# A change to a kernel

A Trainium2 kernel in raw Bass. Each change is traced through the code before it is run; then its result is given, and at the end why.

## The inputs

From the reference program:

~~~python
kernel_name = 'mk_flamingo_gated_d1_seqx_r4_92b591'
~~~

The reference program's inputs, by name, type and shape:

~~~text
x: float32 [8, 100, 1024]
ctx_4096: float32 [8, 361, 1024]
g_xattn: float32 [1]
g_ffn: float32 [1]
L0_ffn_W_gate: float32 [1024, 8]
L0_ffn_b_gate: float32 [8]
L0_ffn_W_e: float32 [8, 1024, 1024]
L0_ffn_b_e: float32 [8, 1024]
~~~

## The kernel

This version passes the check below. Parts that the changes do not touch are left out, as marked.

~~~python
from contextlib import ExitStack
import concourse.bass as bass
from concourse import mybir
F32 = mybir.dt.float32
F32R = mybir.dt.float32r
F16 = mybir.dt.float16
I32 = mybir.dt.int32
ALU = mybir.AluOpType
ACT = mybir.ActivationFunctionType
AX = mybir.AxisListType
P = 128
EPS = 1e-5
TOP_K = 2
STATIC_TILES = 2
FAR = 1000
def gated_block(nc, x, ctx_kv, g_xattn, g_ffn, w_gate, b_gate, w_e, b_e, out):
    B, Q, D = x.shape
    KV = ctx_kv.shape[1]
    E = w_gate.shape[1]
    H = w_e.shape[2]
    KD = D // P
    HB = H // 2
    N_TOK = B * Q
    KV_T = [(a, min(P, KV - a)) for a in range(0, KV, P)]
    LAST = len(KV_T) - 1
    MAX_TILES = -(-N_TOK // P)
    OVER = MAX_TILES - STATIC_TILES
    COLS = E * MAX_TILES
    assert out.shape[0] == N_TOK + P and H == D and E == KD and B % 2 == 0 and E % 2 == 0
    assert N_TOK < FAR
    es = ExitStack()
    with es:
        def sb(name, shape, dt=F32, stack=es):
            return stack.enter_context(nc.sbuf_tensor(name, shape, dt))
        def sem(name):
            return es.enter_context(nc.semaphore(name))
        hn_rows = nc.dram_tensor("hn_rows", [N_TOK + P, D], F32, kind="Internal").ap()
        ident = sb("ident", [P, P])
        before = sb("before", [Q, Q], F16)
        ones = sb("ones", [Q, Q], F16)
# ... lines 41 to 44 left out
        tok_far = sb("tok_far", [Q, B])
        spare_row = sb("spare_row", [P, 1])
        used_shift = sb("used_shift", [P, 1])
        seed_bits = sb("seed_bits", [Q, B + 1], I32)
# ... lines 49 to 51 left out
        gx = sb("gx", [P, 1])
        gf = sb("gf", [P, 1])
        tgx = sb("tgx", [P, 1])
        tgf = sb("tgf", [P, 1])
# ... lines 56 to 61 stand in the diff
        wl = [sb("wl0", [P, KD, H], F32R), None]
        att = ExitStack()
        ctx_t = [sb(f"ctx{p}", [P, len(KV_T), D], stack=att) for p in range(2)]
        ctx_h = sb("ctx_h", [P, len(KV_T), D], F32R, stack=att)
        ctx_l = sb("ctx_l", [P, len(KV_T), D], F32R, stack=att)
        kT = sb("kT", [P, KD, KV], stack=att)
        x_all = sb("x_all", [Q, B, D], stack=att)
        normed = sb("normed", [Q, D], stack=att)
        qT = sb("qT", [P, KD, Q], stack=att)
        probs = sb("probs", [Q, KV], stack=att)
        probsT_h = sb("probsT_h", [P, len(KV_T), Q], F32R, stack=att)
        probsT_l = sb("probsT_l", [P, len(KV_T), Q], F32R, stack=att)
        hnT = sb("hnT", [P, KD, Q], stack=att)
        stats = sb("stats", [Q, B + 1, 2, 6], stack=att)
        mean_var = sb("mean_var", [Q, B + 1, 2], stack=att)
        var_eps = sb("var_eps", [Q, B + 1], stack=att)
        neg_half = sb("neg_half", [Q, B + 1], stack=att)
        half_bits = sb("half_bits", [Q, B + 1], I32, stack=att)
        guess = [sb(f"guess{j}", [Q, B + 1], stack=att) for j in range(NEWTON)]
        guess_sq = sb("guess_sq", [Q, B + 1], stack=att)
        inv_std = sb("inv_std", [Q, B + 1], stack=att)
        shift = sb("shift", [Q, B + 1], stack=att)
# ... lines 84 to 93 left out
        chosen_sum = sb("chosen_sum", [Q, E], F16, stack=att)
        slot_of = sb("slot_of", [Q, E], stack=att)
        picked = sb("picked", [Q, TOP_K, E], stack=att)
        slot_i = sb("slot_i", [Q, TOP_K], I32, stack=att)
        slot_col_i = sb("slot_col_i", [Q, TOP_K], I32, stack=att)
        slot_row_i = sb("slot_row_i", [Q, TOP_K], I32, stack=att)
# ... lines 100 to 103 left out
        slot_acc = sb("slot_acc", [P, COLS], stack=att)
        used = sb("used", [P, COLS], stack=att)
        over_f = sb("over_f", [1, E], stack=att)
        over_i = sb("over_i", [1, E], I32, stack=att)
        over_e = sb("over_e", [1, E], stack=att)
# ... lines 109 to 119 stand in the diff
        xl_over = sb("xl_over", [P, KD, P], F32R)
        bias = sb("bias", [P, H])
        ps = [es.enter_context(nc.psum_tensor(f"ps{j}", [P, 2 * 512], F32)) for j in range(4)]
        turn_bank = [ps[j // 2][:, 512 * (j % 2):512 * (j % 2) + 512] for j in range(4)]
        score_ps = ps[2][0:Q, 0:KV]
        rank_ps = ps[2][0:Q, 368:368 + E]
        count_ps = ps[2][0:Q, 384:384 + E]
        probsT_ps = ps[2][:, 512:512 + len(KV_T) * Q]
# ... lines 128 to 134 stand in the diff
        s_tanh = sem("tanh_ready")
        s_tgf = sem("tgf_half_ready")
        s_zero = sem("spare_rows_zeroed")
        s_x0 = sem("x0_loaded")
# ... lines 139 to 160 left out
        s_h = sem("h_ready")
# ... lines 162 to 164 left out
        s_hnstore = sem("hn_stored")
        s_wh = sem("w_high_ready")
        s_wl = sem("w_low_ready")
        s_wl0 = sem("w_low_ready_first")
        s_wfree = sem("w_used")
# ... lines 170 to 172 left out
        s_sum = sem("chosen_summed")
        s_slot = sem("slot_step")
        s_tok_col = sem("tok_col_ready")
        s_slots_ps = sem("slots_ready")
        s_acc = sem("slots_added")
        s_count = sem("counts_ready")
        s_last = sem("table_step")
# ... lines 180 to 185 stand in the diff
        s_xh = [sem(f"x_high_ready{t}") for t in range(2)]
        s_xl = [sem(f"x_low_ready{t}") for t in range(2)]
        s_mm0 = sem("tile0_multiplied")
        s_yev = [sem(f"y_evacuated{t}") for t in range(2)]
        s_y = sem("y_ready")
        s_added = sem("y_added")
# ... lines 192 to 200 left out
        def wait_apart(eng, semaphore, value):
            if not isinstance(value, int):
                value = eng.to_reg(value)
            eng.wait_ge(s_const, 1)
            eng.wait_ge(semaphore, value)
        def of_batch(tile, b):
# ... lines 207 to 212 stand in the diff
        def stage1(eng, step):
            for s in range(3):
                step(s, s % 2)
            with eng.Fori(1, B // 2 - 1) as i:
                step(2 * i + 1, 1)
                step(2 * i + 2, 0)
            for s in range(B - 1, B + 3):
                step(s, s % 2)
        def parts(s):
            if not isinstance(s, int):
                return True, True, True, True
            return s < B, 1 <= s <= B, 2 <= s <= B + 1, s >= 3
        def stage3(eng, expert):
            expert(0, 0, False)
            expert(1, 1, False)
            with eng.Fori(1, E // 2 - 1) as i:
# ... lines 229 to 234 left out
        def group(s, g):
            if not isinstance(s, int):
                return GROUPS * s - 4 + g
            before_s = sum(NEW * (c < B) + 2 * (2 <= c <= B + 1) for c in range(s))
            return before_s + (g if s < B else g - NEW)
        def group_bank(s, g):
            return turn_bank[(group(s, g) if isinstance(s, int) else g) % 4]
        def evacuated(s, g):
            if not isinstance(s, int):
# ... lines 244 to 247 left out
        def _(sp):
# ... lines 249 to 253 left out
            def load_context(b, p):
                sp.dma_start(ctx_t[p][:, 0:LAST, :],
                             ctx_kv[b, 0:P * LAST, :].rearrange("(a p) d -> p a d", p=P)).then_inc(s_ctx[p], 16)
                first, rows = KV_T[LAST]
                sp.dma_start(ctx_t[p][0:rows, LAST, :], ctx_kv[b, first:KV, :]).then_inc(s_ctx[p], 16)
# ... lines 259 to 263 left out
            first, rows = KV_T[LAST]
            for half, cols in enumerate((slice(0, D // 2), slice(D // 2, D))):
                sp.dma_start(ctx_t[0][:, 0:LAST, cols], ctx_kv[0, 0:first, cols].rearrange("(a p) d -> p a d", p=P)
                             ).then_inc(s_ctx0[half], 16)
                sp.dma_start(ctx_t[0][0:rows, LAST, cols], ctx_kv[0, first:KV, cols]).then_inc(s_ctx0[half], 16)
            sp.dma_start(x_all[:, 1:B, :], x[1:B, :, :].rearrange("b q d -> q b d")).then_inc(s_x, 16)
            load_context(1, 1)
            load_parameters()
            for k in range(KD):
                if k == KD - 1:
                    sp.wait_ge(s_zero, 32)
                load_weights(0, k, s_raw0)
            def step(s, p):
                if isinstance(s, int) and (s == 0 or s > B - 2):
# ... lines 278 to 282 left out
            for k in range(KD):
                sp.wait_ge(s_wl0, k + 1)
                load_weights(1, k, s_raw[k])
            for t in range(2):
                sp.wait_ge(s_gath[t], 16)
            sp.wait_ge(s_table, 1)
# ... lines 289 to 298 left out
                weights_of(2 * i + 1, 1)
            weights_of(E - 2, 0)
            sp.wait_ge(s_yev[1], E - 1)
            load_bias(E - 1)
# ... lines 303 to 308 stand in the diff
                if not isinstance(n, int) or n >= 4:
                    pe.wait_ge(s_evac[g % 2], evacuated(s, g) - 2)
                at = 0
                for rows, src in blocks:
                    mm = nc.tensor.transpose(bank[:, at:at + rows], src, ident[0:rows, 0:rows])
                    at += rows
                mm.then_inc(s_turned, 1)
            def step(s, p):
                has_a, has_b, has_c, has_d = parts(s)
                def turn_context(groups):
                    for g in groups:
                        turn(s, g, [(rows, ctx_t[p][0:rows, a, g * P:(g + 1) * P])
                                    for a, (_, rows) in enumerate(KV_T)])
                if has_a:
                    if isinstance(s, int) and s == 0:
# ... lines 324 to 330 left out
                if has_b:
# ... lines 332 to 334 left out
                    for a, (first, rows) in enumerate(KV_T):
                        mm = nc.tensor.transpose(probsT_ps[0:rows, a * Q:(a + 1) * Q],
                                                 probs[:, first:first + rows], ident[0:Q, 0:Q])
                    mm.then_inc(s_pT, 1)
                if has_d:
                    pe.wait_ge(s_chosen, s - 2)
                    if not isinstance(s, int) or s > 3:
                        pe.wait_ge(s_sum, s - 3)
                    nc.tensor.matmul(rank_ps, before[:, :], chosen[:, :], start=True, stop=False)
                    nc.tensor.matmul(rank_ps, ones[:, :], chosen_sum[:, :], start=False, stop=True).then_inc(s_rank, 1)
# ... lines 345 to 349 left out
                if has_b:
                    after(pe, s_h, s - 1)
                    pe.wait_ge(s_pTl, s)
                    pe.wait_ge(s_cl, s)
                    for n in range(2):
                        cols = slice(n * 512, (n + 1) * 512)
                        for a, (_, rows) in enumerate(KV_T):
                            products = ((probsT_h, ctx_h), (probsT_h, ctx_l), (probsT_l, ctx_h))
                            for c, (weights, values) in enumerate(products):
                                mm = nc.tensor.matmul(att_ps[:, cols], weights[0:rows, a, :], values[0:rows, a, cols],
                                                      start=(a == 0 and c == 0), stop=(a == LAST and c == 2))
                    mm.then_inc(s_att, 1)
                if has_c:
# ... lines 363 to 374 stand in the diff
                for k in range(KD):
                    if has_a:
                        mm = nc.tensor.matmul(score_ps, qT[:, k, :], kT[:, k, :], start=(k == 0), stop=(k == KD - 1))
                        if k == KD - 1:
                            mm.then_inc(s_scores, 1)
                    if has_c and k == 2:
# ... lines 381 to 383 left out
                        if has_d:
                            pe.wait_ge(s_acc, s - 2)
                        for j in range(KD):
# ... lines 387 to 411 stand in the diff
                def turn_over(j):
                    pe.wait_ge(o_gath, 16 * (over_before + j) + 16)
                    turn_rows(over_rows).then_inc(o_xT, 1)
                def multiplover_rows(j):
                    n = over_before + j
                    pe.wait_ge(o_xl, n + 1)
                    pe.wait_ge(o_yev, n + 1)
                    for k in range(KD):
                        mm = multiply(xh_over, xl_over, p, k, over_ps)
# ... lines 421 to 434 stand in the diff
                    mm = multiply(xh[0], xl[0], p, k, y_ps[0])
                mm.then_inc(s_mm0, 1)
                with pe.If(over > 0):
                    multiplover_rows(0)
                    with pe.If(over > 1):
                        with pe.Fori(1, OVER) as j:
                            with pe.If(over > j):
# ... lines 442 to 445 left out
                pe.wait_ge(s_xl[1], e + 1)
                after(pe, s_yev[1], e)
                for k in range(KD):
                    multiply(xh[1], xl[1], p, k, y_ps[1]).then_inc(s_wfree, 1)
# ... lines 450 to 456 stand in the diff
            def normalise(b, column, done_sem):
                nc.scalar.activation(normed[:, :], of_batch(x_all, b), ACT.Identity, bias=shift[:, bass.ds(column, 1)],
                                     scale=inv_std[:, bass.ds(column, 1)]).then_inc(done_sem, 1)
            def split_high(k, dst):
                nc.scalar.activation(at_k(dst, k), at_k(raw, k), ACT.Copy).then_inc(s_wh, 1)
# ... lines 462 to 467 stand in the diff
                nc.scalar.activation(tgf[:, :], gf[:, :], ACT.Tanh).then_inc(s_tanh, 1)
                act.wait_ge(s_tanh, 2)
                nc.scalar.mul(tgf_half[:, :], tgf[:, :], 1.0 / TOP_K).then_inc(s_tgf, 1)
            def step(s, p):
                has_a, has_b, has_c, _ = parts(s)
                if has_a and not (isinstance(s, int) and s == 0):
                    turned(s, 2, kT[:, 2, :], KV)
                if has_a:
                    act.wait_ge(s_xln, 1 if isinstance(s, int) and s == 0 else 2)
                    if not isinstance(s, int) or s >= 3:
                        act.wait_ge(s_turned, group(s - 1, NEW + 1) + 1)
                        act.wait_ge(s_hnstore, 16 * (s - 2))
# ... lines 480 to 482 left out
                    for g in range(0 if isinstance(s, int) and s == 0 else 4, KD - 2, 2):
                        turned(s, g, kT[:, g, :], KV)
                if has_b:
                    act.wait_ge(s_pT, s)
                    rows = KV_T[LAST][1]
                    nc.scalar.activation(probsT_h[:, 0:LAST, :].rearrange("p a q -> p (a q)"),
                                         probsT_ps[:, 0:LAST * Q], ACT.Copy)
                    nc.scalar.activation(probsT_h[0:rows, LAST, :], probsT_ps[0:rows, LAST * Q:(LAST + 1) * Q],
                                         ACT.Copy).then_inc(s_pTh, 1)
# ... lines 492 to 494 left out
                if has_c:
                    act.wait_ge(s_hln, s - 1)
                    if has_a:
                        act.wait_ge(s_turned, group(s, KD + 1) + 1)
                    else:
# ... lines 500 to 505 stand in the diff
                    for a, (_, rows) in enumerate(KV_T):
                        nc.scalar.activation(ctx_h[0:rows, a, :], ctx_t[p][0:rows, a, :], ACT.Copy).then_inc(s_ch, 1)
                if isinstance(s, int) and s == 0:
                    parameters()
                if has_b:
                    act.wait_ge(s_raw0, 16 * KD)
                    split_high(s - 1, wh[0])
                if not isinstance(s, int) or s + 1 < B:
                    turned(s + 1, 0, kT[:, 0, :], KV)
                if has_a:
                    act.wait_ge(s_negmax, s + 1)
                    after(act, s_coef, s)
                    nc.scalar.activation(probs[:, :], score_ps, ACT.Exp, bias=neg_max[:, :],
                                         accum_out=prob_sum[:, :]).then_inc(s_probs, 1)
            stage1(act, step)
# ... lines 521 to 535 stand in the diff
                        act.wait_ge(s_wfree, KD * (e - 2) + k + 1)
                    act.wait_ge(s_raw[k], 16 * e)
                    split_high(k, wh[p])
            def expert(e, p, last):
                over = act.value_load(tile_table[0:1, 0, bass.ds(e, 1)], min_val=0, max_val=OVER)
                over_before = act.value_load(tile_table[0:1, 1, bass.ds(e, 1)], min_val=0, max_val=OVER * E)
                def split_over(j):
                    act.wait_ge(o_xT, over_before + j + 1)
                    split_rows(xh_over).then_inc(o_xh, 1)
                if not last:
                    weights(e + 1, 1 - p, range(0, 2))
                split_tile(e, 1)
                if not last:
                    weights(e + 1, 1 - p, range(2, 5))
                with act.If(over > 0):
                    split_over(0)
                if not last:
                    weights(e + 1, 1 - p, range(5, KD))
                with act.If(over > 1):
                    with act.Fori(1, OVER) as j:
                        with act.If(over > j):
                            act.wait_ge(o_mm, over_before + j)
                            split_over(j)
                    act.nop()
# ... lines 560 to 566 stand in the diff
            def measure(b, column):
                rows = of_batch(x_all, b)
                for half in range(2):
                    last = nc.vector.bn_stats(stats[:, column, half, :], rows[:, half * 512:(half + 1) * 512])
                return last
# ... lines 572 to 580 left out
            def newton(link, j, cols):
                r0 = guess[j][:, cols]
                r1 = guess[j + 1][:, cols] if j + 1 < NEWTON else inv_std[:, cols]
                link(nc.vector.tensor_tensor(guess_sq[:, cols], r0, r0, ALU.mult))
                link(nc.vector.tensor_tensor(guess_sq[:, cols], guess_sq[:, cols], neg_half[:, cols], ALU.mult))
                link(nc.vector.scalar_tensor_tensor(out=r1, in0=guess_sq[:, cols], scalar=1.5, in1=r0,
                                                    op0=ALU.add, op1=ALU.mult))
            def norm_and_choose(call, measured=None, cols=None, chosen_batch=None):
                made = [0]
                link = norm_link(call, made)
                choice = chosen_batch is not None
                if measured is not None:
                    link(measured, True)
                if choice:
                    dve.wait_ge(s_logit_ps, chosen_batch + 1)
                    last = nc.vector.tensor_tensor(logit[:, :], logit_ps, bg[0:Q, :], ALU.add)
                    other = logit[:, :].unsqueeze(1).to_broadcast([Q, E, E])
                    own = logit[:, :].unsqueeze(2).to_broadcast([Q, E, E])
                if cols is not None:
# ... lines 600 to 605 left out
                if cols is not None:
                    last = nc.vector.tensor_scalar(var_eps[:, cols], mean_var[:, cols, 1], EPS, None, ALU.add)
                link(last)
                if choice:
                    last = nc.vector.tensor_tensor(tied[:, :, :], tied[:, :, :], lower_e[:, :, :], ALU.mult)
                if cols is not None:
                    nc.vector.tensor_scalar(neg_half[:, cols], var_eps[:, cols], -0.5, None, ALU.mult)
                    last = nc.vector.tensor_scalar(half_bits[:, cols], var_eps[:, cols].bitcast(I32), 1, -1,
                                                   ALU.logical_shift_right, ALU.bitwise_xor)
                link(last, True)
                if cols is not None:
                    last = nc.vector.tensor_tensor(guess[0][:, cols].bitcast(I32), half_bits[:, cols],
                                                   seed_bits[:, cols], ALU.add)
                if choice:
                    last = nc.vector.tensor_tensor(above[:, :, :], above[:, :, :], tied[:, :, :], ALU.add)
                link(last)
                if choice:
                    last = nc.vector.tensor_reduce(place[:, :], above[:, :, :], AX.X, ALU.add)
                if cols is not None:
# ... lines 625 to 627 left out
                if choice:
                    nc.vector.tensor_scalar(chosen[:, :], place[:, :], float(TOP_K), None, ALU.is_lt).then_inc(s_chosen, 1)
                    nc.vector.tensor_tensor(onehot[:, :, :], place[:, :].unsqueeze(1).to_broadcast([Q, TOP_K, E]),
                                            choice_no[:, :, :], ALU.is_equal).then_inc(s_chosen_own, 1)
                if cols is not None:
                    for j in range(1, NEWTON - 1):
                        newton(link, j, cols)
                    assert made[0] == NORM_STEPS - 3
            def finish_norm(call, cols, ready):
                newton(norm_link(call, [NORM_STEPS - 3]), NEWTON - 1, cols)
                nc.vector.scalar_tensor_tensor(out=shift[:, cols], in0=mean_var[:, cols, 0], scalar=-1.0,
                                               in1=inv_std[:, cols], op0=ALU.mult, op1=ALU.mult).then_inc(ready, 1)
            def locate(b):
# ... lines 641 to 647 left out
                link(nc.vector.tensor_tensor(slot_of[:, :], rank_ps, expert_base[:, :], ALU.add))
                dve.wait_ge(s_chosen_own, b + 1)
                link(nc.vector.tensor_tensor(picked[:, :, :], slot_of[:, :].unsqueeze(1).to_broadcast([Q, TOP_K, E]),
                                             onehot[:, :, :], ALU.mult))
                with nc.allow_low_precision(reason="whole numbers below 2**13"):
                    link(nc.vector.tensor_reduce(slot_i[:, :], picked[:, :, :], AX.X, ALU.add))
# ... lines 654 to 657 left out
                assert made[0] == SLOT_STEPS
                for c in range(TOP_K):
                    nc.vector.tensor_scalar(at_row[:, c, :], iota_slot[:, :], slot_row[:, c:c + 1], None, ALU.is_equal)
                    last = nc.vector.tensor_scalar(tok_col[:, c, :], iota_col[:, :], slot_col[:, c:c + 1],
                                                   tok_far[:, bass.ds(b, 1)], ALU.is_equal, ALU.mult)
                last.then_inc(s_tok_col, 1)
                nc.vector.tensor_tensor(chosen_sum[:, :], chosen_sum[:, :], chosen[:, :], ALU.add).then_inc(s_sum, 1)
            def add_slots(b):
# ... lines 666 to 671 stand in the diff
            dve.wait_ge(s_const, 1)
            dve.wait_ge(s_x0, 16)
            norm_and_choose(0, measure(0, 0), slice(0, 1))
            finish_norm(0, slice(0, 1), s_xln)
# ... lines 676 to 681 stand in the diff
                if has_a:
                    for g in range(1, KD - 4, 2):
                        turned(s, g, kT[:, g, :], KV)
                if isinstance(s, int) and s == 1:
                    cols = slice(x_early.start, x_early.stop)
                    norm_and_choose(1, x_measured[0], cols)
                    finish_norm(1, cols, s_xln)
                elif not isinstance(s, int) or 2 <= s <= B + 1:
                    if has_d:
                        wait_apart(dve, s_hn, s - 2)
                    finish_norm(s, columns(s - 1), s_hln)
                if has_a:
                    turned(s, KD - 3, kT[:, KD - 3, :], KV)
                if has_b:
                    dve.wait_ge(s_pTh, s)
                    rows = KV_T[LAST][1]
                    nc.vector.tensor_tensor(probsT_l[:, 0:LAST, :].rearrange("p a q -> p (a q)"), probsT_ps[:, 0:LAST * Q],
                                            probsT_h[:, 0:LAST, :].rearrange("p a q -> p (a q)"), ALU.subtract)
                    nc.vector.tensor_tensor(probsT_l[0:rows, LAST, :], probsT_ps[0:rows, LAST * Q:(LAST + 1) * Q],
                                            probsT_h[0:rows, LAST, :], ALU.subtract).then_inc(s_pTl, 1)
# ... lines 702 to 704 left out
                if has_b:
# ... lines 706 to 709 left out
                    nc.vector.tensor_tensor(coef[:, :], inv_sum[:, :], tgx[0:Q, :], ALU.mult).then_inc(s_coef, 1)
                if isinstance(s, int) and s == 0:
                    dve.wait_ge(s_x, 16)
                    for b in x_early:
                        x_measured[0] = measure(b, b)
                if isinstance(s, int) and s == 1:
                    for b in x_late:
                        measure(b, b)
                if has_d:
                    locate(s - 3)
                if has_b:
                    dve.wait_ge(s_coef, s)
                    dve.wait_ge(s_att, s)
# ... lines 723 to 735 stand in the diff
                    dve.wait_ge(s_scores, s + 1)
                    after(dve, s_probs, s)
                    nc.vector.tensor_reduce(neg_max[:, :], score_ps, AX.X, ALU.max, negate=True).then_inc(s_negmax, 1)
            def split_low(e, k, p):
                dve.wait_ge(s_wh, KD * (e + 1) + k + 1)
                nc.vector.tensor_tensor(at_k(wl[p], k), at_k(raw, k), at_k(wh[p], k), ALU.subtract).then_inc(s_wl, 1)
# ... lines 742 to 747 left out
            dve.wait_ge(s_acc, B)
            link(nc.vector.tensor_scalar(used[:, :], slot_acc[:, :], 0.0, used_shift[:, 0:1], ALU.is_lt, ALU.mult))
            nc.vector.scalar_tensor_tensor(out=slot_token[:, :], in0=slot_acc[:, :], scalar=spare_row[:, 0:1],
                                           in1=used[:, :], op0=ALU.add, op1=ALU.add).then_inc(s_slot_token, 1)
            dve.wait_ge(s_count, 1)
            link(nc.vector.tensor_scalar(over_f[:, :], count_ps[0:1, :], float(-STATIC_TILES * P + P - 1), 0.0,
                                         ALU.add, ALU.max))
# ... lines 755 to 757 left out
            link(nc.vector.tensor_tensor(over_m[:, :, :], lower_e[0:1, :, :],
                                         over_e[:, :].unsqueeze(1).to_broadcast([1, E, E]), ALU.mult))
            link(nc.vector.tensor_reduce(over_b[:, :], over_m[:, :, :], AX.X, ALU.add))
            nc.vector.tensor_copy(tile_table[:, 1, :], over_b[:, :]).then_inc(s_table, 1)
            dve.wait_ge(s_hstore, 16 * B)
# ... lines 763 to 774 stand in the diff
            def finish(banks, dst, evacuated_sem, n, ready):
                nc.vector.tensor_tensor(dst[:, :], banks[:, :], bias[:, :], ALU.add).then_inc(evacuated_sem, 1)
                dve.wait_ge(evacuated_sem, n)
                nc.vector.tensor_scalar(dst[:, :], dst[:, :], 0.0, tgf_half[:, 0:1], ALU.max, ALU.mult
                                        ).then_inc(ready, 1)
            def evacuate(e, t):
                if t == 0:
                    dve.wait_ge(s_mm0, e + 1)
                else:
                    dve.wait_ge(s_wfree, KD * e + KD)
                dve.wait_ge(s_bias, 16 * e + 16)
                if not (isinstance(e, int) and e == 0 and t == 0):
                    dve.wait_ge(s_added, 16 * (2 * e + t))
                finish(y_ps[t], y, s_yev[t], e + 1, s_y)
            def expert(e, p, last):
                over = dve.value_load(tile_table[0:1, 0, bass.ds(e, 1)], min_val=0, max_val=OVER)
                over_before = dve.value_load(tile_table[0:1, 1, bass.ds(e, 1)], min_val=0, max_val=OVER * E)
                def split_over(j):
                    dve.wait_ge(o_xh, over_before + j + 1)
                    split_rows(xl_over, xh_over).then_inc(o_xl, 1)
                def evacuate_over(j):
                    n = over_before + j
                    dve.wait_ge(o_mm, n + 1)
                    finish(over_ps, over_rows, o_yev, n + 2, o_y)
                if not last:
                    weights(e + 1, 1 - p, range(0, 2))
                split_tile(e, 1)
                if not last:
                    weights(e + 1, 1 - p, range(2, 5))
                with dve.If(over > 0):
                    split_over(0)
                evacuate(e, 0)
                if not last:
                    weights(e + 1, 1 - p, range(5, KD))
                with dve.If(over > 0):
                    evacuate_over(0)
                    with dve.If(over > 1):
                        with dve.Fori(1, OVER) as j:
                            with dve.If(over > j):
                                split_over(j)
                                evacuate_over(j)
                        dve.nop()
                    dve.nop()
# ... lines 818 to 824 stand in the diff
            made = [0]
            def link(ins):
                made[0] += 1
# ... lines 828 to 830 left out
            link(g.memset(ident[:, :], 0.0))
# ... lines 832 to 834 left out
            link(g.iota(seed_bits[:, :], [[0, B + 1]], base=SEED_BITS, channel_multiplier=0))
            link(g.memset(ones[:, :], 1.0))
            link(g.memset(chosen_sum[:, :], 0.0))
            link(g.memset(slot_acc[:, :], 0.0))
# ... lines 839 to 842 left out
            link(g.iota(expert_base[:, :], [[MAX_TILES * P, E]], base=0, channel_multiplier=0,
                        allow_small_or_imprecise_dtypes=True))
            link(g.iota(tok_far[:, :], [[Q, B]], base=-FAR, channel_multiplier=1, allow_small_or_imprecise_dtypes=True))
            link(g.iota(spare_row[:, :], [[0, 1]], base=N_TOK, channel_multiplier=1, allow_small_or_imprecise_dtypes=True))
            link(g.iota(used_shift[:, :], [[0, 1]], base=FAR - N_TOK, channel_multiplier=-1,
                        allow_small_or_imprecise_dtypes=True))
            pool.wait_ge(s_const0, made[0])
            link(g.affine_select(out=ident[:, :], in_=ident[:, :], compare_op=ALU.not_equal, fill=1.0, base=0,
# ... lines 851 to 853 left out
            link(g.affine_select(out=lower_e[:, :, :], in_=lower_e[:, :, :], compare_op=ALU.is_gt, fill=0.0, base=0,
                                 pattern=[[1, E], [-1, E]], channel_multiplier=0))
            pool.wait_ge(s_const0, made[0])
# ... lines 857 to 862 stand in the diff
                    wait_apart(pool, s_hn, s - 1)
                    g.dma_start(hn_rows[bass.ds((s - 2) * Q, Q), :], normed[:, :]).then_inc(s_hnstore, 16)
# ... lines 865 to 870 stand in the diff
                        last = g.tensor_tensor(ctx_l[0:rows, a, :], ctx_t[p][0:rows, a, :], ctx_h[0:rows, a, :],
                                               ALU.subtract)
                    last.then_inc(s_cl, 1)
                if has_b:
                    pool.wait_ge(s_wh, s)
                    g.tensor_tensor(at_k(wl[0], s - 1), at_k(raw, s - 1), at_k(wh[0], s - 1),
                                    ALU.subtract).then_inc(s_wl0, 1)
            stage1(pool, step)
            pool.wait_ge(s_slot_token, 1)
# ... lines 880 to 896 stand in the diff
            def add_tile(e, t, p):
                pool.wait_ge(s_y, 2 * e + t + 1)
                if not (isinstance(e, int) and e == 0 and t == 0):
                    wait_apart(pool, s_added, 16 * (2 * e + t))
                add_rows(y, idx_now[:, 2 * p + t:2 * p + t + 1], s_added)
            def expert(e, p, last):
                over = pool.value_load(tile_table[0:1, 0, bass.ds(e, 1)], min_val=0, max_val=OVER)
                over_before = pool.value_load(tile_table[0:1, 1, bass.ds(e, 1)], min_val=0, max_val=OVER * E)
                idx = idx_now[:, 2 * STATIC_TILES:2 * STATIC_TILES + 1]
                def gather_over(j):
                    g.tensor_copy(idx, slot_token[:, bass.ds(e * MAX_TILES + STATIC_TILES + j, 1)]).then_inc(o_idx, 1)
                    wait_apart(pool, o_idx, over_before + j + 1)
                    gather(over_rows, idx, o_gath)
                def add_over(j):
                    n = over_before + j
                    wait_apart(pool, o_y, n + 1)
                    add_rows(over_rows, idx, o_added)
                    wait_apart(pool, o_added, 16 * n + 16)
                with pool.If(over > 0):
                    gather_over(0)
                if not last:
                    gather_tile(e + 1, 0, 1 - p)
                    gather_tile(e + 1, 1, 1 - p)
                add_tile(e, 0, p)
                with pool.If(over > 0):
                    wait_apart(pool, s_added, 32 * e + 16)
                    add_over(0)
                    with pool.If(over > 1):
                        with pool.Fori(1, OVER) as j:
                            with pool.If(over > j):
                                gather_over(j)
                                add_over(j)
# ... lines 929 to 935 stand in the diff
            pool.wait_ge(s_added, 16 * 2 * E)
NEWTON = 3
SEED_BITS = 0x5F3759DF + 1
NORM_STEPS = 5 + 3 * NEWTON
SLOT_STEPS = 5
_INS = ["x", "ctx_4096", "g_xattn", "g_ffn", "L0_ffn_W_gate", "L0_ffn_b_gate", "L0_ffn_W_e", "L0_ffn_b_e"]
def kernel(**inputs):
# ... lines 943 to 947 left out
    for name in _INS:
        a = np.ascontiguousarray(inputs[name])
        arrays[f"in_{name}"] = a
        args.append(nc.dram_tensor(f"in_{name}", a.shape, mybir.dt.from_np(a.dtype), kind="ExternalInput").ap())
# ... lines 952 to 956 left out
~~~

## The check

Each version is built for the chip and then run in the instruction-level simulator with its race detector on. The run must end, and the outputs must be finite and agree with the reference within bounds. A version can fail by a data race, a semaphore race, a deadlock, NaN or inf, wrong values, a read of memory that it has not written, or a refusal by the build. The simulator fills memory that was never written with NaN and refuses most reads of bytes that still belong to an earlier tile.

## Change 1, to the kernel above

~~~diff
--- before.py
+++ after.py
@@ -56,6 +56,8 @@
         tgf_half = sb("tgf_half", [P, 1])
         tile_table = sb("tile_table", [1, 2, E], I32)
         slot_token = sb("slot_token", [P, COLS], I32)
+        early_flag = sb("early_flag", [1, 1], I32)
+        early_token = sb("early_token", [P, 1], I32)
         idx_now = sb("idx_now", [P, 2 * STATIC_TILES + 1], I32)
         raw = sb("raw", [P, KD, H])
         wh = [sb("wh0", [P, KD, H], F32R), None]
@@ -109,11 +111,16 @@
         over_m = sb("over_m", [1, E, E], stack=att)
         over_b = sb("over_b", [1, E], stack=att)
         att.close()
+        xg, xh, xl = [], [], []
+        xg.append(sb("xg0", [P, D]))
+        xh.append(sb("xh0", [P, KD, P], F32R))
+        xl.append(sb("xl0", [P, KD, P], F32R))
+        assert 3 * D <= len(KV_T) * D
         wh[1] = sb("wh1", [P, KD, H], F32R)
         wl[1] = sb("wl1", [P, KD, H], F32R)
-        xg = [sb(f"xg{t}", [P, D]) for t in range(2)]
-        xh = [sb(f"xh{t}", [P, KD, P], F32R) for t in range(2)]
-        xl = [sb(f"xl{t}", [P, KD, P], F32R) for t in range(2)]
+        xg.append(sb("xg1", [P, D]))
+        xh.append(sb("xh1", [P, KD, P], F32R))
+        xl.append(sb("xl1", [P, KD, P], F32R))
         y = sb("y", [P, H])
         over_rows = sb("over_rows", [P, D])
         xh_over = sb("xh_over", [P, KD, P], F32R)
@@ -128,7 +135,8 @@
         logit_ps = ps[2][0:Q, 840:840 + E]
         slot_ps = ps[2][:, 864:864 + COLS]
         att_ps = ps[3][0:Q, 0:D]
-        xT_ps, over_ps, *y_ps = ps
+        xT_ps, over_ps = ps[0], ps[1]
+        y_ps = (ps[3], ps[2])
         s_params = sem("params_loaded")
         s_const0 = sem("const_filled")
         s_const = sem("const_ready")
@@ -180,6 +188,9 @@
         s_table = sem("tile_table_ready")
         s_slot_token = sem("slot_token_ready")
         s_bias = sem("bias_loaded")
+        s_early_count = sem("early_count_ready")
+        s_early_step = sem("early_step")
+        s_early = sem("early_flag_ready")
         s_idx = sem("idx_staged")
         s_gath = [sem(f"gathered{t}") for t in range(2)]
         s_xT = [sem(f"x_turned{t}") for t in range(2)]
@@ -207,6 +218,10 @@
             return tile[:, bass.ds(b, 1), :].rearrange("q a n -> q (a n)")
         def at_k(tile, k):
             return tile[:, bass.ds(k, 1), :].rearrange("p a n -> p (a n)")
+        EARLY_K = 3
+        def load_early(eng):
+            eng.wait_ge(s_early, 1)
+            return eng.value_load(early_flag[0:1, 0:1], min_val=0, max_val=1)
         def after(eng, semaphore, value):
             if not (isinstance(value, int) and value == 0):
                 eng.wait_ge(semaphore, value)
@@ -303,6 +318,29 @@
         @block.tensor
         def _(pe):
             pe.wait_ge(s_const, 1)
+            early = []
+            def turn_rows(rows):
+                for k in range(KD):
+                    mm = nc.tensor.transpose(xT_ps[:, k * P:(k + 1) * P], rows[:, k * P:(k + 1) * P], ident[:, :])
+                return mm
+            def turn_tile(e, t):
+                pe.wait_ge(s_gath[t], 16 * e + 16)
+                turn_rows(xg[t]).then_inc(s_xT[t], 1)
+            def multiply(high, low, p, k, into):
+                products = ((high, wh[p]), (high, wl[p]), (low, wh[p]))
+                for c, (rows, weights) in enumerate(products):
+                    for n in range(2):
+                        mm = nc.tensor.matmul(into[:, n * HB:(n + 1) * HB], rows[:, k, :],
+                                              weights[:, k, n * HB:(n + 1) * HB],
+                                              start=(k == 0 and c == 0), stop=(k == KD - 1 and c == 2))
+                return mm
+            def multiply_early(ks):
+                with pe.If(early[0] > 0):
+                    pe.wait_ge(s_xl[0], 1)
+                    pe.wait_ge(s_h, B)
+                    for k in ks:
+                        pe.wait_ge(s_wl0, k + 1)
+                        multiply(xh[0], xl[0], 0, k, y_ps[0])
             def turn(s, g, blocks):
                 bank = group_bank(s, g)
                 n = group(s, g)
@@ -363,12 +401,17 @@
                     pe.wait_ge(s_hn, s - 1)
                     for g in range(2):
                         turn(s, NEW + g, [(Q, normed[:, k * P:(k + 1) * P]) for k in range(4 * g, 4 * g + 4)])
+                if isinstance(s, int) and s == B + 2:
+                    multiply_early(range(1, EARLY_K))
                 if has_d:
                     pe.wait_ge(s_tok_col, s - 2)
                     for c in range(TOP_K):
                         mm = nc.tensor.matmul(slot_ps, at_row[:, c, :], tok_col[:, c, :], start=(c == 0),
                                               stop=(c == TOP_K - 1))
                     mm.then_inc(s_slots_ps, 1)
+                if isinstance(s, int) and s == B:
+                    pe.wait_ge(s_sum, B - 2)
+                    nc.tensor.matmul(count_ps, ones[:, :], chosen_sum[:, :], start=True, stop=True).then_inc(s_early_count, 1)
                 if has_a:
                     pe.wait_ge(s_evac[0], evacuated(s, KD))
                     pe.wait_ge(s_evac[1], evacuated(s, KD + 1))
@@ -387,25 +430,16 @@
                             mm = nc.tensor.matmul(logit_ps, hnT[:, j, :], wg[:, j, :], start=(j == 0),
                                                   stop=(j == KD - 1))
                         mm.then_inc(s_logit_ps, 1)
+                if isinstance(s, int) and s == B:
+                    early.append(load_early(pe))
+                    with pe.If(early[0] > 0):
+                        turn_tile(0, 0)
+                if isinstance(s, int) and s == B + 1:
+                    multiply_early(range(0, 1))
             stage1(pe, step)
             pe.wait_ge(s_sum, B)
             pe.wait_ge(s_acc, B)
             nc.tensor.matmul(count_ps, ones[:, :], chosen_sum[:, :], start=True, stop=True).then_inc(s_count, 1)
-            def turn_rows(rows):
-                for k in range(KD):
-                    mm = nc.tensor.transpose(xT_ps[:, k * P:(k + 1) * P], rows[:, k * P:(k + 1) * P], ident[:, :])
-                return mm
-            def turn_tile(e, t):
-                pe.wait_ge(s_gath[t], 16 * e + 16)
-                turn_rows(xg[t]).then_inc(s_xT[t], 1)
-            def multiply(high, low, p, k, into):
-                products = ((high, wh[p]), (high, wl[p]), (low, wh[p]))
-                for c, (rows, weights) in enumerate(products):
-                    for n in range(2):
-                        mm = nc.tensor.matmul(into[:, n * HB:(n + 1) * HB], rows[:, k, :],
-                                              weights[:, k, n * HB:(n + 1) * HB],
-                                              start=(k == 0 and c == 0), stop=(k == KD - 1 and c == 2))
-                return mm
             def expert(e, p, last):
                 over = pe.value_load(tile_table[0:1, 0, bass.ds(e, 1)], min_val=0, max_val=OVER)
                 over_before = pe.value_load(tile_table[0:1, 1, bass.ds(e, 1)], min_val=0, max_val=OVER * E)
@@ -421,14 +455,20 @@
                     mm.then_inc(o_mm, 1)
                 pe.wait_ge(s_xl[0], e + 1)
                 after(pe, s_yev[0], e)
+                first = isinstance(e, int) and e == 0
                 for k in range(KD):
-                    if k == 1:
+                    if k == (5 if first else 1):
                         turn_tile(e, 1)
-                    if k == 5:
+                    if k == (7 if first else 5):
                         with pe.If(over > 0):
                             wait_apart(pe, s_xl[1], e + 1)
                             turn_over(0)
-                    if isinstance(e, int) and e == 0:
+                    if first and k < EARLY_K:
+                        with pe.If(early[0] < 1):
+                            pe.wait_ge(s_wl0, k + 1)
+                            multiply(xh[0], xl[0], p, k, y_ps[0])
+                        continue
+                    if first:
                         pe.wait_ge(s_wl0, k + 1)
                     else:
                         pe.wait_ge(s_wl, KD * (e - 1) + k + 1)
@@ -450,7 +490,8 @@
                     if k == KD // 2 and not last:
                         turn_tile(e + 1, 0)
             pe.wait_ge(s_table, 1)
-            turn_tile(0, 0)
+            with pe.If(early[0] < 1):
+                turn_tile(0, 0)
             stage3(pe, expert)
         @block.scalar
         def _(act):
@@ -462,6 +503,16 @@
             def turned(s, g, dst, cols):
                 act.wait_ge(s_turned, group(s, g) + 1)
                 nc.scalar.activation(dst, group_bank(s, g)[:, 0:cols], ACT.Copy).then_inc(s_evac[0], 1)
+            def split_rows(high):
+                return nc.scalar.activation(high[:, :, :].rearrange("p k m -> p (k m)"), xT_ps[:, :], ACT.Copy)
+            def split_tile(e, t):
+                act.wait_ge(s_xT[t], e + 1)
+                if t == 0:
+                    after(act, s_mm0, e)
+                else:
+                    after(act, s_wfree, KD * e)
+                split_rows(xh[t]).then_inc(s_xh[t], 1)
+            early = []
             def parameters():
                 act.wait_ge(s_params, 64)
                 nc.scalar.activation(tgx[:, :], gx[:, :], ACT.Tanh).then_inc(s_tanh, 1)
@@ -500,6 +551,10 @@
                         act.wait_ge(s_turned, group(s - 1, NEW + 1) + 1)
                         act.wait_ge(s_hnstore, 16 * (s - 2))
                     normalise(s - 2, B, s_hn)
+                    if isinstance(s, int) and s == B + 1:
+                        early.append(load_early(act))
+                        with act.If(early[0] > 0):
+                            split_tile(0, 0)
                     turned(s, NEW, hnT[:, 0:4, :].rearrange("p k q -> p (k q)"), 4 * Q)
                 if has_a:
                     after(act, s_att, s)
@@ -521,15 +576,6 @@
             act.wait_ge(s_slot_token, 1)
             act.wait_ge(s_hstore, 16 * B)
             act.wait_ge(s_hnstore, 16 * B)
-            def split_rows(high):
-                return nc.scalar.activation(high[:, :, :].rearrange("p k m -> p (k m)"), xT_ps[:, :], ACT.Copy)
-            def split_tile(e, t):
-                act.wait_ge(s_xT[t], e + 1)
-                if t == 0:
-                    after(act, s_mm0, e)
-                else:
-                    after(act, s_wfree, KD * e)
-                split_rows(xh[t]).then_inc(s_xh[t], 1)
             def weights(e, p, ks):
                 for k in ks:
                     if not (isinstance(e, int) and e == 1):
@@ -560,7 +606,8 @@
                 if not last:
                     split_tile(e + 1, 0)
             act.wait_ge(s_table, 1)
-            split_tile(0, 0)
+            with act.If(early[0] < 1):
+                split_tile(0, 0)
             stage3(act, expert)
         @block.vector
         def _(dve):
@@ -666,6 +713,16 @@
                 dve.wait_ge(s_slots_ps, b + 1)
                 after(dve, s_acc, b)
                 nc.vector.tensor_tensor(slot_acc[:, :], slot_acc[:, :], slot_ps, ALU.add).then_inc(s_acc, 1)
+            def start_early():
+                dve.wait_ge(s_acc, B - 2)
+                nc.vector.tensor_scalar(used[:, 0:1], slot_acc[:, 0:1], 0.0, used_shift[:, 0:1], ALU.is_lt,
+                                        ALU.mult).then_inc(s_early_step, 1)
+                dve.wait_ge(s_early_step, 1)
+                nc.vector.scalar_tensor_tensor(out=early_token[:, :], in0=slot_acc[:, 0:1], scalar=spare_row[:, 0:1],
+                                               in1=used[:, 0:1], op0=ALU.add, op1=ALU.add)
+                dve.wait_ge(s_early_count, 1)
+                nc.vector.tensor_scalar(early_flag[:, :], count_ps[0:1, 0:1], float(P), None, ALU.is_ge
+                                        ).then_inc(s_early, 1)
             def turned(s, g, dst, cols):
                 dve.wait_ge(s_turned, group(s, g) + 1)
                 nc.vector.tensor_copy(dst, group_bank(s, g)[:, 0:cols]).then_inc(s_evac[1], 1)
@@ -676,6 +733,13 @@
             x_early, x_late = range(1, B - 3), range(B - 3, B)
             def columns(s):
                 return slice(x_late.start if isinstance(s, int) and s == 1 else B, B + 1)
+            def split_rows(low, high):
+                return nc.vector.tensor_tensor(low[:, :, :].rearrange("p k m -> p (k m)"), xT_ps[:, :],
+                                               high[:, :, :].rearrange("p k m -> p (k m)"), ALU.subtract)
+            def split_tile(e, t):
+                dve.wait_ge(s_xh[t], e + 1)
+                split_rows(xl[t], xh[t]).then_inc(s_xl[t], 1)
+            early = []
             x_measured = [None]
             def step(s, p):
                 has_a, has_b, has_c, has_d = parts(s)
@@ -723,13 +787,20 @@
                     rows = of_batch(x_all, s - 1)
                     nc.vector.scalar_tensor_tensor(out=rows, in0=att_ps, scalar=coef[:, 0:1], in1=rows,
                                                    op0=ALU.mult, op1=ALU.add).then_inc(s_h, 1)
+                if isinstance(s, int) and s == B + 1:
+                    early.append(load_early(dve))
+                    with dve.If(early[0] > 0):
+                        split_tile(0, 0)
                 if has_c:
                     turned(s, NEW + 1, hnT[:, 4:8, :].rearrange("p k q -> p (k q)"), 4 * Q)
                 if has_d:
                     add_slots(s - 3)
                 if has_b:
                     wait_apart(dve, s_h, s)
-                    norm_and_choose(s + 1, measure(s - 1, B), columns(s), s - 2 if has_c else None)
+                    measured = measure(s - 1, B)
+                    if isinstance(s, int) and s == B:
+                        start_early()
+                    norm_and_choose(s + 1, measured, columns(s), s - 2 if has_c else None)
                 elif has_c:
                     norm_and_choose(s + 1, chosen_batch=s - 2)
                 if has_a:
@@ -763,12 +834,6 @@
             dve.wait_ge(s_hnstore, 16 * B)
             dve.wait_ge(s_tgf, 1)
             dve.nop().then_inc(o_yev, 1)
-            def split_rows(low, high):
-                return nc.vector.tensor_tensor(low[:, :, :].rearrange("p k m -> p (k m)"), xT_ps[:, :],
-                                               high[:, :, :].rearrange("p k m -> p (k m)"), ALU.subtract)
-            def split_tile(e, t):
-                dve.wait_ge(s_xh[t], e + 1)
-                split_rows(xl[t], xh[t]).then_inc(s_xl[t], 1)
             def weights(e, p, ks):
                 for k in ks:
                     split_low(e - 1, k, p)
@@ -818,7 +883,8 @@
                 if not last:
                     split_tile(e + 1, 0)
                 evacuate(e, 1)
-            split_tile(0, 0)
+            with dve.If(early[0] < 1):
+                split_tile(0, 0)
             stage3(dve, expert)
         @block.gpsimd
         def _(pool):
@@ -857,6 +923,20 @@
             pool.nop().then_inc(s_const, 1)
             for rows in (out, hn_rows):
                 g.dma_start(rows[N_TOK:N_TOK + P, :], raw[:, KD - 1, :]).then_inc(s_zero, 16)
+            def gather(dst, idx, done_sem, rows=hn_rows):
+                g.indirect_dma_start(dst[:, :], None, rows, bass.IndirectOffsetOnAxis(idx, 0)).then_inc(done_sem, 16)
+            def gather_tile(e, t, p, tokens=None, rows=hn_rows):
+                idx = idx_now[:, 2 * p + t:2 * p + t + 1]
+                if not (isinstance(e, int) and e == 0):
+                    pool.wait_ge(s_xT[t], e)
+                if not (isinstance(e, int) and e < 2):
+                    pool.wait_ge(s_added, 32 * (e - 2) + 16 * t + 16)
+                if tokens is None:
+                    tokens = slot_token[:, bass.ds(e * MAX_TILES + t, 1)]
+                g.tensor_copy(idx, tokens).then_inc(s_idx, 1)
+                wait_apart(pool, s_idx, 2 * e + t + 1)
+                gather(xg[t], idx, s_gath[t], rows)
+            early = []
             def step(s, p):
                 has_a, has_b, has_c, _ = parts(s)
                 if has_c:
@@ -865,6 +945,12 @@
                 if has_b:
                     wait_apart(pool, s_h, s)
                     g.dma_start(out[bass.ds((s - 1) * Q, Q), :], of_batch(x_all, s - 1)).then_inc(s_hstore, 16)
+                if isinstance(s, int) and s == B:
+                    early.append(load_early(pool))
+                    with pool.If(early[0] > 0):
+                        pool.wait_ge(s_zero, 32)
+                        pool.wait_ge(s_hnstore, 16 * (B - 1))
+                        gather_tile(0, 0, 0, early_token[:, :], hn_rows[0:(B - 2) * Q, :])
                 if has_a:
                     for a, (_, rows) in enumerate(KV_T):
                         pool.wait_ge(s_ch, 3 * s + a + 1)
@@ -880,17 +966,6 @@
             pool.wait_ge(s_zero, 32)
             pool.wait_ge(s_hstore, 16 * B)
             pool.wait_ge(s_hnstore, 16 * B)
-            def gather(dst, idx, done_sem):
-                g.indirect_dma_start(dst[:, :], None, hn_rows, bass.IndirectOffsetOnAxis(idx, 0)).then_inc(done_sem, 16)
-            def gather_tile(e, t, p):
-                idx = idx_now[:, 2 * p + t:2 * p + t + 1]
-                if not (isinstance(e, int) and e == 0):
-                    pool.wait_ge(s_xT[t], e)
-                if not (isinstance(e, int) and e < 2):
-                    pool.wait_ge(s_added, 32 * (e - 2) + 16 * t + 16)
-                g.tensor_copy(idx, slot_token[:, bass.ds(e * MAX_TILES + t, 1)]).then_inc(s_idx, 1)
-                wait_apart(pool, s_idx, 2 * e + t + 1)
-                gather(xg[t], idx, s_gath[t])
             def add_rows(rows, idx, added):
                 g.indirect_dma_start(out, bass.IndirectOffsetOnAxis(idx, 0), rows[:, :], None,
                                      compute_op=ALU.add).then_inc(added, 16)
@@ -929,7 +1004,8 @@
                         pool.nop()
                     pool.nop()
                 add_tile(e, 1, p)
-            gather_tile(0, 0, 0)
+            with pool.If(early[0] < 1):
+                gather_tile(0, 0, 0)
             gather_tile(0, 1, 0)
             pool.wait_ge(s_table, 1)
             stage3(pool, expert)
~~~

### Trace

1. The hunks in order.
- `early_flag` and `early_token` are added ahead of `idx_now`.
- `xg0`, `xh0`, `xl0` are allocated straight after `att.close()`; `wh1` and `wl1` follow, then `xg1`, `xh1`, `xl1`.
- PSUM: `y_ps` becomes `(ps[3], ps[2])`; `over_ps` stays `ps[1]`.
- Three semaphores are added: `s_early_count`, `s_early_step`, `s_early`.
- `EARLY_K = 3` and `load_early` are new.
- PE: helpers move up. An early count matmul and a conditional `turn_tile(0, 0)` come at s=B, k=0 products at B+1, k=1,2 at B+2. Expert 0 skips those k when early and turns at k=5 and k=7.
- ACT and DVE: conditional `split_tile(0, 0)` at B+1. DVE: `start_early` at s=B.
- Pool: conditional gather at s=B from `hn_rows[0:(B-2)*Q]`. Later copies run only under `early[0] < 1`.

2. Which steps are Python integers? `stage1` ends with `for s in range(B - 1, B + 3)`, so B, B+1 and B+2 are integers and each hook fires once. `parts(B)` gives b, c, d; `parts(B+1)` gives c, d; `parts(B+2)` gives d only. The ACT hook at B+1 sits under `has_c`, so it is emitted.

3. SBUF overlay. `ctx0` is the first `att` tile, so the three new tiles (3·D floats) land on it, and the assert bounds them by `len(KV_T)*D`. Is `ctx_t[0]` dead when the Pool gathers at step B? B is even, so batch B-1 uses p=1 and batch B-2 is the last on p=0. Its readers are PE transposes, ACT `ctx_h` copies and Pool `ctx_l` subtractions, all in step B-2. The Pool waits `s_h >= B`; that DVE write follows `s_att`, which follows the PE's wait on `s_cl`. Every reader is ordered before the gather. ACT's write of `xh0` follows `s_xT[0]`, and DVE's write of `xl0` follows `s_xh[0]`, so both inherit that order.

4. The shifted tiles. `wh1` and `wl1` move up by 12 KiB and `xg1` by 8 KiB; `y` and later tiles keep their offsets apart from the two tiny additions. ACT still waits `s_slot_token`, `s_hstore` 16·B and `s_hnstore` 16·B before any expert-1 weights. The Pool keeps the same waits before `gather_tile(0, 1, 0)`. SP waits on both `s_gath` semaphores, and `s_gath[1]` still implies those stores.

5. Early count. PE at B waits `s_sum` B-2, so `chosen_sum` holds batches 0..B-3. Can DVE alter it meanwhile? Its next update is `locate(B-2)` in step B+1, whereas `start_early` waits `s_early_count` in step B. `count_ps` is in the first bank of `ps[2]`. DVE's rank read precedes `s_sum`, and no scores exist at B. The rank group has closed with `stop=True`, so a `start` clearing that bank's bits harms nothing. The next PE write there is the rank at B+1, after PE itself waited `s_early`. The PE logit writes beside DVE's count read are in the other bank of `ps[2]`.

6. DVE arithmetic. `add_slots(B-3)` brings `s_acc` to B-2, as awaited. A filled slot holds tok-1000; adding N_TOK+p and then 1000-N_TOK-p gives tok. Column 0 is expert 0, tile 0. With count >= 128 all 128 slots are filled by tokens below (B-2)·Q, within the slice. `used[:, 0:1]` is waited through `s_early_step`. `early_token` carries no increment itself, but the flag write behind it does. The Trainium skill's TensorE page describes VectorE as strict FIFO, and its PSUM page says engine-attached updates fire on completion, so `s_early` covers both writes; `probsT_l` uses the same two-write form.

7. `measured` now gets its link after `start_early`. The increment is attached to the `bn_stats` instruction object, as with `x_measured[0]`. No branch lies between, so the chain count is unchanged.

8. Deadlock at B? DVE's `start_early` needs the PE count matmul, which needs `s_sum` B-2 from `locate(B-3)`, earlier on DVE. DVE then needs logits B-1, which PE issues before `load_early`. PE then waits `s_gath[0]`. The Pool needs `s_hn` B-1, `s_h` B, `s_early` and its own stores, none of which requires later PE work. The value 16·(B-1) is the full total of the stores issued for batches 0..B-2, so no later increment can fill it.

9. PSUM for the early turn. NEW is 10: each step has KD context groups and two x groups, and GROUPS=12 matches `GROUPS * s - 4`. Groups before step B number 12B-4, so hn groups at B use banks 0 and 1, which are `ps[0]` = `xT_ps`. Are they evacuated? The exact waits in lines 381 to 383 are left out, but the logits read `hnT`, which those evacuations produce, and come before the turn. At B+1 the count is 12B-2, giving banks 2 and 3, `ps[1]`; `xT_ps` is not overwritten before ACT and DVE read it. B+2 has no hn turn.

10. Step B+1. DVE posts `s_hln`, then locates batch B-2. ACT normalises batch B-1, then waits `s_xT[0]` 1, already due from PE's step B. DVE waits `s_xh[0]` after `locate`, so PE's slot matmul has `s_tok_col`. PE's logits need `hnT` from both engines after their splits, with no dependence back on PE. Its products then wait `s_xl[0]`, `s_h` B and `s_wl0` 1. There is no cycle.

11. Accumulation in `ps[3]`. The last `att_ps` read is closed by `pe.wait_ge(s_h, B)`. k=0 starts both banks; k=1,2 at B+2 continue; expert 0 resumes at k=3 and stops at k=7. Intervening matmuls write `ps[0]` and `ps[2]`, so no `start` clears `ps[3]`. On the other path k=0..2 run under `early[0] < 1`, giving the same group. The `continue` skips only the ordinary wait and multiply, and `mm` is set from k=3.

12. Does anything suffer from `y_ps[1] = ps[2]`? Tile 1 products wait `s_xl[1]`, posted by DVE only in `stage3`, after its count and slot reads. The tile 1 turn at k=5 waits its gather, and PE already waited `s_xl[0]`, so `xT_ps` is free. The overflow turn at k=7 waits `s_xl[1]`; the ACT and DVE work behind it needs only the k=5 turn and expert-1 weights loaded through `s_wl0`.

13. Counts on both paths. `s_idx` reaches 1 then 2, `s_gath[0]` 16, and `s_xT[0]`, `s_xh[0]`, `s_xl[0]` 1 each. `idx_now[:, 0:1]` keeps the same tokens for `add_tile`. The gather slice excludes the batch B-1 row store, so their DRAM ranges are disjoint. Zeroing is covered by `s_zero`. Operands are legal: the DMA touches no PSUM and the Pool touches SBUF only.

14. No fault was found. The riskiest access is the early gather into `ctx_t[0]`'s bytes followed by the turn into `xT_ps`; the Pool's wait on `s_h` B and the group parity at B+1 close these. The remaining doubt is in the left-out lines and the builder's handling of the extra branches. The forecast is a pass.

Verdict before the run: it passes the check (chance of passing: 85 in 100).

### Result

The version failed with a data race.

~~~text
RaceCondition: Single-core race (core 0)
READ(tile_table) without proper synchronization with prior op WRITE(tile_table) which is DVE instruction #465, but this READ is only synchronized with DVE instructions through #464.
Prior Instruction I-4723 : DVE TensorCopy wait:S[table_step]>=7 out=[dt.int32@tile_table_set+8:[[16, 1], [1, 8]]] in=[dt.float32@over_b_set:[[8, 1], [1, 8]]]  update:S[tile_table_ready]++1
Current Instruction I-4744 : DVE TensorLoad out=[R[DVE_tmp_load_tile_table_4743]] in=[dt.int32@tile_table_set+8:[[16, 1], [1, 1]]] 
~~~

## Trying a fix

The message names two DVE instructions: the `TensorCopy` #465, which writes `tile_table[:, 1, :]` and increments `tile_table_ready` (`s_table`), and a later `TensorLoad` from row 1, which is `over_before` in DVE's `expert`. The load is ordered only after #464. Before the change DVE had no printed wait of its own on `s_table`; `split_tile(0, 0)` waited `s_xh[0]` 1, and ACT posted that only after `act.wait_ge(s_table, 1)`. Now ACT posts it at step B+1, ahead of the table, and `with dve.If(early[0] < 1):` skips DVE's late wait when the flag is set. A repair must order #465 before `stage3` on both paths. A DVE wait on `s_table` ahead of the branch does so without delaying the early split. PE, ACT, Pool and SP each already wait `s_table` unconditionally.

~~~diff
--- before.py
+++ after.py
@@ -884,4 +884,5 @@
                     split_tile(e + 1, 0)
                 evacuate(e, 1)
+            dve.wait_ge(s_table, 1)
             with dve.If(early[0] < 1):
                 split_tile(0, 0)
~~~

DVE waits for the increment on its own table copy before the first load in `expert`, on both paths. The increment is already issued ahead of the wait, so no cycle and no count changes. PE's last `att` reads are closed by `s_count`, and the stores by `s_hstore` and `s_hnstore`. The remaining risk is another order lost with the skipped late copies, or a fault in left-out lines. Chance of passing: 85 in 100.

The patched version passed the check.

The run bears out that the race was the missing order on DVE's path; the patched version was not run on a chip. The patch cures the fault: the wait counts the write's own increment on both paths. The early split at B+1 keeps its place and no part of the change is given up. The printed lines show no other engine that reads `tile_table` without a wait on `s_table`.

## Why change 1 failed

The deciding rule is that DVE's load needs a wait or an explicit drain that covers the completion of DVE's own write, for example a wait on that write's increment or on one that another engine posts after it has itself waited for the write. It comes from the race message, and the Trainium skill's VectorE page supports it: the DRAIN after every DVE op does not make a same-engine read-after-write safe without a semaphore. On a chip a stale `over_before` could be loaded and used in the overflow waits.

The trace in hindsight. No step visited DVE's `value_load` of `tile_table`. Step 13 comes nearest: it recounts `s_xh[0]` as 1 on both paths. It checks the value, not what the wait had carried, and the orders lost by skipping the late copy were never listed.

DVE's two loads stand first in `expert`, ahead of `split_tile(e, 1)`, so that later wait comes too late to order them.

Step 14's "No fault was found" is false, and it names the `ctx_t[0]` overlay and `xT_ps` as the riskiest places, where the message reports nothing and the patched version passed with both unchanged. Step 6 rests partly on strict FIFO. It reaches the flag through an attached increment, so it does not make the same error, but same-engine order alone would not have covered the table read. The overlay offsets in step 4 and the group counts in step 9 recount correctly.

To carry over. When a wait becomes conditional or its increment moves earlier, list every earlier write it ordered transitively, including the engine's own writes read back by `value_load`, and find another wait for each on the path that skips it.
